# A change to a kernel

A Trainium2 kernel in raw Bass. Each change is traced through the code before it is run; then its result is given, and at the end why.

## The inputs

From the reference program:

~~~python
kernel_name = 'mk_seq_preln_d2_jaxref_r8_d3afc8'
~~~

The reference program's inputs, by name, type and shape:

~~~text
L0_attn_x: float32 [8, 512, 128]
L0_attn_wq: float32 [128, 16, 64]
L0_attn_bq: float32 [16, 64]
L0_attn_wk: float32 [128, 16, 64]
L0_attn_bk: float32 [16, 64]
L0_attn_wv: float32 [128, 16, 64]
L0_attn_bv: float32 [16, 64]
L0_attn_wo: float32 [16, 64, 128]
L0_attn_bo: float32 [128]
L0_ffn_w_gate: float32 [352, 128]
L0_ffn_w_up: float32 [352, 128]
L0_ffn_w_down: float32 [128, 352]
L1_attn_Wq: float32 [128, 16, 8]
L1_attn_Wk: float32 [128, 16, 8]
L1_attn_Wv: float32 [128, 16, 8]
L1_attn_Wout: float32 [16, 8, 128]
L1_ffn_norm_w: float32 [128]
L1_ffn_w1: float32 [512, 128]
L1_ffn_w3: float32 [512, 128]
L1_ffn_w2: float32 [128, 512]
L1_ffn_gate_w: float32 [8, 128]
L1_ffn_a1: float32 [8, 16, 128]
L1_ffn_b1: float32 [8, 512, 16]
L1_ffn_a3: float32 [8, 16, 128]
L1_ffn_b3: float32 [8, 512, 16]
L1_ffn_a2: float32 [8, 16, 512]
L1_ffn_b2: float32 [8, 128, 16]
~~~

## The kernel

This version passes the check below. Parts that the changes do not touch are left out, as marked.

~~~python
from contextlib import ExitStack
import numpy as np
import concourse.bass as bass
# ... lines 4 to 9 stand in the diff
AX = mybir.AxisListType
P = 128
NB, S, D = 8, 512, 128
NT = S // P
HD = 1024
NC0 = HD // P
EPS_LN, EPS_ATT, EPS_RMS = 1e-5, 1e-6, 1e-6
I0 = 352
QB = 16
KT0 = [(0, 128), (128, 128), (256, 96)]
H1, DH = 16, 8
F1, E1, R1 = 512, 8, 16
NF = F1 // P
# ... lines 23 to 27 left out
class Steps:
    def __init__(self, eng, sem, i=0, per=0):
        self.eng, self.sem, self.base, self.n, self.per = eng, sem, (i * per if per else 0), 0, per
    def step(self, ins):
        ins.then_inc(self.sem, 1)
        self.n += 1
        return self.base + self.n
    def wait(self, value=None):
        self.eng.wait_ge(self.sem, self.base + self.n if value is None else value)
# ... lines 37 to 41 left out
def wait_apart(eng, turns, sem, value):
    eng.wait_ge(sem, value)
    eng.sem_inc(turns, 1)
LAST = NB - 1
RING = 4
RING_BANKS = (1, 2, 3, 7)
def is_seq(i, b):
    return isinstance(i, int) and i == b
def wait_if(eng, sem, value):
    if not isinstance(value, int) or value > 0:
        eng.wait_ge(sem, value)
# ... lines 53 to 58 left out
def seq(i):
    return bass.ds(i * S, S)
def tile_of(buf, i, t):
    return buf[:, bass.ds(i * NT + t, 1), :].rearrange("p a d -> p (a d)")
def statistics(nc, g, dve, ch, src, k=0):
    for t in range(NT):
        ch.step(nc.vector.bn_stats(g.st[:, k, t, :], src(t)))
    wait_apart(dve, g.turns_v, ch.sem, ch.base + ch.n)
# ... lines 67 to 70 left out
def apply_norm(nc, g, dve, ch, src, dst, ready, skip=0, k=0):
    dve.wait_ge(g.factor_ready, ready)
    for t in range(NT):
        ch.step(nc.vector.tensor_scalar(dst(t), src(t)[:, skip:D], g.mv[:, k, t, 0:1], g.factor[:, k, t:t + 1], ALU.subtract, ALU.mult))
    ch.wait()
def norm_factor(nc, g, pool, ch, ready, rms=False, k=0):
    wait_apart(pool, g.turns_g, g.stats_ready, ready)
    ch.link(nc.gpsimd.tensor_scalar(g.vare[:], g.mv[:, k, :, 1], EPS_LN, 1.0, ALU.add, ALU.mult))
# ... lines 79 to 82 left out
    ch.link(nc.gpsimd.tensor_tensor(g.vare[:], g.fac1[:], g.fac1[:], ALU.mult))
    ch.link(nc.gpsimd.tensor_tensor(g.vare[:], g.vare[:], g.mv[:, k, :, 1], ALU.mult))
    wait_apart(pool, g.turns_g, ch.sem, ch.base + ch.n)
    ch.link(nc.gpsimd.tensor_scalar(g.vare[:], g.vare[:], EPS_RMS, 1.0, ALU.add, ALU.mult))
    ch.link(nc.gpsimd.tensor_tensor(g.vare[:], g.vare[:], g.mhalf[:], ALU.pow))
    nc.gpsimd.tensor_tensor(g.factor[:, k, :], g.fac1[:], g.vare[:], ALU.mult).then_inc(g.factor_ready, 1)
# ... lines 89 to 110 left out
def attention0(nc, g, w):
    X, XN, xs, xT, PRE, ident = g.X, g.XN, g.xs, g.xT, g.PRE, g.ident
    with ExitStack() as ctx:
        def sb(name, shape, dt=F32):
            return ctx.enter_context(nc.sbuf_tensor(name, shape, dt))
        def sem(name):
            return ctx.enter_context(nc.semaphore(name))
        PS = g.PS
# ... lines 119 to 132 left out
        x0_loaded, x_loaded, w_loaded = sem("x0_loaded"), sem("x_loaded"), sem("a_w_loaded")
        consts, w_ready, dve_setup = sem("a_consts"), sem("a_w_ready"), sem("a_dve_setup")
        dve_norm, normed, staged = sem("a_dve_norm"), sem("a_normed"), sem("a_staged")
        turned, xT_ready, kq_ready, e_ready = sem("a_turned"), sem("a_xT_ready"), sem("a_kq_ready"), sem("a_e_ready")
        elu_ready = sem("a_elu_ready")
        kq_done, g_ready, g_read, ks_ready = sem("a_kq_done"), sem("a_g_ready"), sem("a_g_read"), sem("a_ks_ready")
        kv_steps, av_ready, aw_ready = sem("a_kv_steps"), sem("a_av_ready"), sem("a_aw_ready")
        ln_ready, z_ready, ratio_ready = sem("a_ln_ready"), sem("a_z_ready"), sem("a_ratio_ready")
        out_ready, out_kept = sem("a_out_ready"), sem("a_out_kept")
        w_steps, w_quantised, padded = sem("a_w_steps"), sem("a_w_quantised"), sem("a_padded")
# ... lines 143 to 147 left out
        def _(sp):
# ... lines 149 to 155 left out
            for dst, src in loads:
                sp.dma_start(dst, src).then_inc(w_loaded, 16)
# ... lines 158 to 161 left out
            for dst, src in g.later_loads:
                sp.dma_start(dst, src).then_inc(g.later_loaded, 16)
# ... lines 164 to 166 left out
        def _(pe):
            def turn_x(i):
                pe.wait_ge(staged, i * 16 + 16)
                wait_if(pe, xT_ready, i)
# ... lines 171 to 173 left out
            def k_or_q(i, u):
                if u == 0:
                    pe.wait_ge(xT_ready, i + 1)
                wait_if(pe, kq_done, i * 16 + u + 1 - RING)
                bank = PS[:, RING_BANKS[u % RING], :]
# ... lines 179 to 193 left out
            def output(i, slot, chunks):
# ... lines 195 to 201 left out
                if chunks[-1] == NC0 - 1:
                    ins.then_inc(out_ready, 1)
# ... lines 204 to 222 left out
        def _(act):
            def keep_x(i):
                act.wait_ge(turned, i + 1)
                nc.scalar.activation(xT[:, :], PS[:, 0, :], ACT.Copy).then_inc(xT_ready, 1)
            def log(i, slot, c):
                if c == 0:
                    act.wait_ge(ks_ready, i + 1)
                nc.scalar.activation(Qs[:, slot, c, :], Qs[:, slot, c, :], ACT.Ln, bias=eps_c[:, 0:1], scale=ks[:, c:c + 1]).then_inc(ln_ready, 1)
            def quotient(i, slot, c):
                act.wait_ge(ln_ready, i * NC0 + c + 2)
                nc.scalar.activation(Qs[:, slot, c:c + 2, :], Qs[:, slot, c:c + 2, :], ACT.Exp, bias=lneps[:, 0:1], scale=-1.0).then_inc(z_ready, 1)
# ... lines 234 to 253 left out
        def _(pool):
# ... lines 255 to 258 left out
            def weigh(i):
                pool.wait_ge(av_ready, i + 1)
                wait_if(pool, out_ready, i)
                nc.gpsimd.tensor_tensor(AW[:, :, :], WO[:, :, :], av[:, :].unsqueeze(2).broadcast_to([P, NC0, D]), ALU.mult).then_inc(aw_ready, 1)
            def ratio(i, slot, c):
                wait_apart(pool, g.turns_g, z_ready, i * 4 + c // 2 + 1)
                nc.gpsimd.tensor_scalar(Qs[:, slot, c:c + 2, :], Qs[:, slot, c:c + 2, :], -1.0, 1.0, ALU.mult, ALU.add).then_inc(ratio_ready, 1)
# ... lines 266 to 282 left out
            for r in (2, 5, 8):
                nc.gpsimd.memset(g.ffn_w[:, r, :], 0.0).then_inc(padded, 1)
# ... lines 285 to 290 left out
        def _(dve):
# ... lines 292 to 299 left out
            def key_sums(i):
# ... lines 301 to 304 left out
                nc.vector.tensor_tensor(GV[:, :, :], gps, WVT[:, :, :], ALU.mult).then_inc(g_read, 1)
# ... lines 306 to 313 left out
                nc.vector.tensor_tensor(av[:, :], kv[:, :], rk[:, :], ALU.mult).then_inc(av_ready, 1)
            def keep_output(i):
                dve.wait_ge(out_ready, i + 1)
                nc.vector.tensor_copy(PRE[:, seq(i)], PS[:, 6, :]).then_inc(out_kept, 1)
# ... lines 318 to 345 left out
            nc.vector.tensor_tensor(WK[:], WK[:], wk_row[:], ALU.subtract).then_inc(dve_setup, 1)
            nc.vector.tensor_tensor(WQ[:], WQ[:], wq_row[:], ALU.subtract).then_inc(dve_setup, 1)
# ... lines 348 to 351 left out
            nc.vector.tensor_tensor(WVT[:, :, :], WVT[:, :, :], rk[:, :].unsqueeze(2).broadcast_to([P, NC0, P]), ALU.subtract).then_inc(dve_setup, 1)
# ... lines 353 to 365 left out
class Projection:
    def __init__(self, nc, g, sb, sem):
# ... lines 368 to 372 left out
        self.xT, self.qkf, self.rem = (g.PRE[:, 2 * k * S:2 * (k + 1) * S].rearrange("p (m s) -> p m s", m=2) for k in range(3))
        self.qk_rows = nc.dram_tensor("qk_rows", [2, 2, 2, 51, NPAIR * S], BF16, kind="Internal").ap()
        (self.staged, self.turned, self.xT_ready, self.q_ready, self.k_ready, self.qf_ready, self.kf_ready, self.part1,
         self.part2, self.rem1, self.part3, self.parts_out, self.s_ready, self.max_ready) = (sem("p_" + n) for n in (
             "staged", "turned", "xT_ready", "q_ready", "k_ready", "qf_ready", "kf_ready", "part1", "part2", "rem1",
             "part3", "parts_out", "s_ready", "max_ready"))
        self.rows_in = [sem("p_rows_in%d" % h) for h in range(NHALF)]
# ... lines 380 to 391 left out
    def rows(self, sp, n, slot, h):
# ... lines 393 to 396 left out
        for par in range(2):
            own, heads = slice(64 * par, 64 * par + 51), slice(4 * h, 4 * h + 4)
            for m, dst in enumerate((self.qS[own, slot, heads, :], self.kS[own, slot, heads, :])):
                src = self.qk_rows[slot, m, par].rearrange("r (a s) -> r a s", a=NPAIR)[:, heads, :]
                sp.dma_start(dst, src).then_inc(self.rows_in[h], 16)
# ... lines 402 to 406 left out
    def project(self, pe, i, slot, weight, done):
        pe.wait_ge(self.xT_ready, i + 1)
        self.nc.tensor.matmul(self.g.PS[:, 0, :], weight[:, :], self.xT[:, slot, :], start=True, stop=True).then_inc(done, 1)
    def keep_x(self, act, i, slot):
        act.wait_ge(self.turned, i + 1)
        self.nc.scalar.activation(self.xT[:, slot, :], self.g.PS[:, 0, :], ACT.Copy).then_inc(self.xT_ready, 1)
    def keep(self, act, i, m, done, kept):
# ... lines 414 to 416 left out
        self.nc.scalar.activation(self.qkf[:, m, :], self.g.PS[:, 0, :], ACT.Copy, scale=(DH ** -0.5 if m == 0 else 1.0)).then_inc(kept, 1)
        act.wait_ge(kept, i + 1)
        self.nc.scalar.activation(self.parts[:, m, 0, :], self.qkf[:, m, :], ACT.Copy).then_inc(self.part1, 1)
    def second_part(self, act, i, m):
        act.wait_ge(self.rem1, i * 2 + m + 1)
        self.nc.scalar.activation(self.parts[:, m, 1, :], self.rem[:, m, :], ACT.Copy).then_inc(self.part2, 1)
    def first_rest(self, pool, i, m):
        pool.wait_ge(self.part1, i * 2 + m + 1)
        self.nc.gpsimd.tensor_tensor(self.rem[:, m, :], self.qkf[:, m, :], self.parts[:, m, 0, :], ALU.subtract).then_inc(self.rem1, 1)
    def third_part(self, pool, i, m):
        pool.wait_ge(self.part2, i * 2 + m + 1)
        self.nc.gpsimd.tensor_tensor(self.parts[:, m, 2, :], self.rem[:, m, :], self.parts[:, m, 1, :], ALU.subtract).then_inc(self.part3, 1)
def ffn0(nc, g):
    X, XN, PRE, ident, PS, pr = g.X, g.XN, g.PRE, g.ident, g.PS, g.projection
    with ExitStack() as ctx:
        def sb(name, shape, dt=F32):
            return ctx.enter_context(nc.sbuf_tensor(name, shape, dt))
        def sem(name):
            return ctx.enter_context(nc.semaphore("b_" + name))
# ... lines 436 to 443 left out
        (gelu_ready, staged, turned, att_added, xq_ready, xq_turned, xqT_ready, gate_ready, silu_ready, h_made, hq_ready,
         hq_turned, hqT_ready, down_ready, down_added, xq_steps, h_steps, final_steps, w_turned, w_kept,
         h_rounded, up_ready, rescale_steps, cleared, cleared2, fixed_out, xn_ready, x_rounded, tail_steps,
         out_normed) = (sem(n) for n in (
# ... lines 448 to 458 left out
        def _(sp):
            def stage(i):
                if not is_seq(i, 0):
                    sp.wait_ge(turned, i)
                sp.dma_start(gs[:, :], PRE[:, seq(i)]).then_inc(staged, 16)
# ... lines 464 to 469 left out
            for slot in range(2):
                for m in range(2):
                    for par in range(2):
                        sp.dma_start(pr.qk_rows[slot, m, par, 48:51, :].rearrange("r (a s) -> r a s", a=NPAIR),
                                     pr.fixed[:, m, :].unsqueeze(1).broadcast_to([3, NPAIR, S])).then_inc(fixed_out, 16)
# ... lines 475 to 484 left out
        def _(pe):
# ... lines 486 to 497 left out
            def gate_up(i, half):
                if half == 0:
                    pe.wait_ge(xqT_ready, i + 1)
                if not (half == 0 and is_seq(i, 0)):
                    pe.wait_ge(h_made, i * 2 + half)
# ... lines 503 to 507 left out
            def down(i, half):
                pe.wait_ge(hq_ready, i * 2 + half + 1)
                if not (half == 0 and is_seq(i, 0)):
                    pe.wait_ge(hqT_ready, (i * 2 + half) * 2)
# ... lines 512 to 515 left out
                pe.wait_ge(hqT_ready, (i * 2 + half) * 2 + 2)
# ... lines 517 to 560 left out
        def _(act):
            def keep_xq(i):
                act.wait_ge(xq_turned, i + 1)
                nc.scalar.activation(xqT[:, :], PS[:, 0, :], ACT.Copy).then_inc(xqT_ready, 1)
            def silu(i, half):
                act.wait_ge(gate_ready, i * 2 + half + 1)
                if not (half == 0 and is_seq(i, 0)):
                    act.wait_ge(h_made, i * 2 + half)
                nc.scalar.activation(sg[:, :, :], PS[:, 2:4, 0:I0], ACT.Silu).then_inc(silu_ready, 1)
            def keep_h(i, half):
                act.wait_ge(hq_turned, i * 2 + half + 1)
                if not (half == 0 and is_seq(i, 0)):
                    act.wait_ge(down_ready, i * 2 + half)
                nc.scalar.activation(hqT[:, :, 0:2, :], PS[:, 6:8, 0:2 * P].rearrange("p b (r n) -> p b r n", r=2), ACT.Copy).then_inc(hqT_ready, 1)
                nc.scalar.activation(hqT[0:96, :, 2, :], PS[0:96, 6:8, 2 * P:3 * P], ACT.Copy).then_inc(hqT_ready, 1)
# ... lines 576 to 608 left out
            for part in (slice(0, S), slice(S, NB * S)):
                nc.scalar.activation(PRE[:, part], PRE[:, part], ACT.Gelu_apprx_tanh, bias=g.bo_c[:, 0:1]).then_inc(gelu_ready, 1)
            nc.scalar.preload_act_table_set("silu_and_others")
            act.wait_ge(w_turned, 2)
            nc.scalar.activation(g.wgT[:, :], PS[:, 2, 0:I0], ACT.Copy).then_inc(w_kept, 1)
            nc.scalar.activation(g.wuT[:, :], PS[:, 3, 0:I0], ACT.Copy).then_inc(w_kept, 1)
            nc.scalar.activation(g.wdT[:, 0:2, :], PS[:, 4, 0:2 * P].rearrange("p (r n) -> p r n", r=2), ACT.Copy).then_inc(w_kept, 1)
            nc.scalar.activation(g.wdT[0:96, 2, :], PS[0:96, 4, 2 * P:3 * P], ACT.Copy).then_inc(w_kept, 1)
# ... lines 617 to 624 left out
        def _(pool):
            def factor(n, k):
# ... lines 627 to 632 left out
                wait_apart(pool, g.turns_g, ch.sem, ch.base + ch.n)
                nc.gpsimd.tensor_scalar(shift[:, k, :], shift[:, k, :], -1.0, 1.0, ALU.mult, ALU.mult).then_inc(g.factor_ready, 1)
# ... lines 635 to 640 left out
            def rescale_h(i, half):
                pool.wait_ge(h_rounded, i * 2 + half + 1)
                ch = Steps(pool, rescale_steps, i * 2 + half, 1)
                rescale(nc.gpsimd, ch, hh[:, half, :, :].rearrange("p j (b k) -> p (j b) k", k=QB), q_h[half]).then_inc(hq_ready, 1)
# ... lines 645 to 674 left out
        def _(dve):
            def whole(i):
                return X[:, bass.ds(i * NT, NT), :].rearrange("p a d -> p (a d)")
            def add_att(i):
                dve.wait_ge(turned, i + 1)
                nc.vector.tensor_tensor(whole(i), whole(i), PS[:, 0, :], ALU.add).then_inc(att_added, 1)
# ... lines 681 to 693 left out
            def make_h(i, half):
                dve.wait_ge(up_ready, i * 2 + half + 1)
                dve.wait_ge(silu_ready, i * 2 + half + 1)
                if not is_seq(i, 0):
                    dve.wait_ge(hq_turned, i * 2 + half - 1)
                nc.vector.tensor_tensor(hh[:, half, :, :], sg[:, :, :], PS[:, 4:6, 0:I0], ALU.mult).then_inc(h_made, 1)
            def quantise_h(i, half):
                dve.wait_ge(h_made, i * 2 + half + 1)
                if not is_seq(i, 0):
                    dve.wait_ge(hq_ready, i * 2 + half - 1)
                ch = Steps(dve, h_steps, i * 2 + half, QSTEPS)
                quantise(nc, ch, hh[:, half, :, :].rearrange("p j (b k) -> p (j b) k", k=QB), q_h[half]).then_inc(h_rounded, 1)
                ch.end()
            def add_down(i):
                dve.wait_ge(down_ready, i * 2 + 2)
                nc.vector.tensor_tensor(whole(i), whole(i), PS[:, 1, :], ALU.add).then_inc(down_added, 1)
# ... lines 710 to 744 left out
def ring(n, last=False):
    return (n if last else n + (n >= 14) + (n >= 34)) % 3
def attention1(nc, g):
    X, XN, xs, ident, PS = g.X, g.XN, g.xs, g.ident, g.PS
    with ExitStack() as ctx:
        def sb(name, shape, dt=F32):
            return ctx.enter_context(nc.sbuf_tensor(name, shape, dt))
        def sem(name):
            return ctx.enter_context(nc.semaphore("c_" + name))
        OTs, onT = g.PRE[:, 6 * S:7 * S], g.PRE[:, 7 * S:8 * S]
        halves = sb("halves", [P, 4, P], BF16)
# ... lines 756 to 764 left out
        qS, kS, xT = pr.qS, pr.kS, pr.xT
        turned, xT_ready, q_ready, k_ready, qf_ready, kf_ready, rows_in, s_ready, max_ready = (
            pr.turned, pr.xT_ready, pr.q_ready, pr.k_ready, pr.qf_ready, pr.kf_ready, pr.rows_in, pr.s_ready, pr.max_ready)
        scm = nc.dram_tensor("max_rows", [NHALF, 2, 3, 4 * S], BF16, kind="Internal").ap()
        consts, v_done, v_ready, max_read, max_steps, m_parts, m_turned, m_row = (sem(n) for n in (
            "consts", "v_done", "v_ready", "max_read", "max_steps", "m_parts", "m_turned", "m_row"))
        m_out, m_in = ([sem(n + str(h)) for h in range(NHALF)] for n in ("m_out", "m_in"))
        (exp_ready, masked, pv_ready, ot_kept, ot_turned, rc_ready, o_normed, on_turned, onT_ready,
         att_ready, att_added, norm_steps) = (sem(n) for n in (
# ... lines 774 to 816 left out
        def _(pe):
# ... lines 818 to 836 left out
            def maxima(i, slot, quad, u, ring_pair):
                if u == 0 and quad % 2 == 0:
                    pe.wait_ge(rows_in[quad // 2], i * 64 + 64)
                for n in range(0, len(UNIT_MAX[u]), 2):
                    both = UNIT_MAX[u][n:n + 2]
                    for j, col, k in both:
                        q, key = operands(slot, quad, j)
                        W, bank = (k + 1) * P, PS[:, 1 + 2 * ring_pair + j % 2, :]
# ... lines 845 to 851 left out
            def scores(i, slot, quad, u, ring_pair):
                if u == 0 and quad % 2 == 0:
                    pe.wait_ge(m_in[quad // 2], i * 32 + 32)
                for j, col, k in UNIT_MAX[u]:
                    q, key = operands(slot, quad, j)
                    kt, W = 3 - k, (k + 1) * P
# ... lines 858 to 860 left out
            def weighted_v(i, slot, quad, kts):
# ... lines 862 to 865 left out
                for kt in kts:
                    u0, W = {0: (0, 512), 1: (2, 384), 2: (4, 256), 3: (2, 128)}[kt]
# ... lines 868 to 889 left out
            def project_v(i, slot):
                pe.wait_ge(xT_ready, i + 1)
# ... lines 892 to 1009 left out
        def _(act):
            def keep_v(i, slot):
                act.wait_ge(v_done, i + 1)
                nc.scalar.activation(VA[:, slot, :, :, 0:DH], PS[:, 0, :].rearrange("p (t h e) -> p t h e", t=NT, e=DH), ACT.Copy).then_inc(v_ready, 1)
            def keep_maxima(i, h):
                act.wait_ge(m_turned, i * 2 + h + 1)
                wait_if(act, m_out[h], i * 16)
                nc.scalar.activation(mrow[:, h, :], PS[0:24, 0, :].bitcast(BF16)[:, 0:S], ACT.Copy).then_inc(m_row, 1)
            def keep_ot(i, quad):
                act.wait_ge(pv_ready, i * 4 + quad + 1)
                wait_if(act, ot_turned, i * 4 + quad)
                nc.scalar.activation(OTs[:, :], PS[:, 7, :], ACT.Copy).then_inc(ot_kept, 1)
            def keep_on(i):
                act.wait_ge(on_turned, i + 1)
                nc.scalar.activation(onT[:, :], PS[:, 0, :], ACT.Copy).then_inc(onT_ready, 1)
# ... lines 1025 to 1071 left out
        def _(pool):
# ... lines 1073 to 1076 left out
            def period(i, slot):
                first, last = is_seq(i, 0), is_seq(i, LAST)
                for step, (quad, u) in enumerate(STEPS):
                    wait_apart(pool, g.turns_g, exp_ready, i * 20 + step + 1)
                    banks = PT[:, quad % 2, u, :].rearrange("p (b n) -> p b n", b=4 if u == 4 else 2)
                    for c in ((0, 3 * P) if u in (2, 3) else (0,)):
                        v = banks[:, :, c:c + P]
                        nc.gpsimd.affine_select(out=v, in_=v, pattern=[[0, 4 if u == 4 else 2], [1, P]], compare_op=ALU.is_ge,
                                                fill=0.0, base=0, channel_multiplier=-1).then_inc(masked, 1)
# ... lines 1086 to 1103 left out
        def _(dve):
# ... lines 1105 to 1117 left out
            def split_maxima(i, h):
                dve.wait_ge(max_read, i * 20 + 10 * h + 10)
                ch = Steps(dve, max_steps, i * 2 + h, 3)
                hs = slice(4 * h, 4 * h + 4)
# ... lines 1122 to 1124 left out
                ch.link(nc.vector.tensor_tensor(mr, nm, mp(0), ALU.subtract))
                ch.link(nc.vector.tensor_copy(mp(1), mr))
                nc.vector.tensor_tensor(mp(2), mr, mp(1), ALU.subtract).then_inc(m_parts, 1)
                ch.end()
            def divide(i, quad):
# ... lines 1130 to 1133 left out
                nc.vector.tensor_tensor(on[:, :, 4 * quad:4 * quad + 4, :], ot[:, :, :, 0:DH],
                                        rc[:, :, :].unsqueeze(3).broadcast_to([P, NT, 4, DH]), ALU.mult).then_inc(o_normed, 1)
# ... lines 1136 to 1146 left out
            def period(i, slot):
                first, last = is_seq(i, 0), is_seq(i, LAST)
                for step, (quad, u) in enumerate(STEPS):
# ... lines 1150 to 1161 left out
            nc.vector.tensor_copy(halves[:, :, :], g.halves_f[:, :, :]).then_inc(consts, 1)
            nc.vector.tensor_copy(identb[:, :], ident[:, :]).then_inc(consts, 1)
            for n, (quad, u) in enumerate(STEPS):
# ... lines 1165 to 1169 left out
            add(LAST)
            apply(LAST)
def ffn1(nc, g, out):
    X, XN, xs, ident, PS = g.X, g.XN, g.xs, g.ident, g.PS
    NS = 22
    with ExitStack() as ctx:
        def sb(name, shape, dt=F32):
            return ctx.enter_context(nc.sbuf_tensor(name, shape, dt))
        def sem(name):
# ... lines 1179 to 1185 stand in the diff
        oh = sb("oh", [P, 2, NT, E1])
        ohl = sb("ohl", [P, 2, NT, E1])
        top = sb("top", [P, 2, NT])
        gap, gap_tanh = sb("gap", [P, NT]), sb("gap_tanh", [P, NT])
# ... lines 1190 to 1208 stand in the diff
        def _(sp):
            def stage(i):
                if not is_seq(i, 0):
                    sp.wait_ge(turned, i)
                sp.dma_start(xs[:, :, :], XN[:, bass.ds(i * NT, NT), :]).then_inc(staged, 16)
            def store(i):
                sp.wait_ge(added, i + 1)
                sp.dma_start(out[bass.ds(i, 1), :, :].rearrange("b (t p) d -> p (b t) d", p=P),
                             X[:, bass.ds(i * NT, NT), :]).then_inc(stored, 16)
            stage(0)
            stage(1)
            with sp.Fori(0, NB - 2) as j:
                stage(j + 2)
                store(j)
            store(NB - 2)
            store(LAST)
# ... lines 1225 to 1245 stand in the diff
                tgt = PS[0:NS, 0, :].bitcast(BF16)
                for t in range(NT):
                    ins = nc.tensor.transpose(tgt[:, t * P:(t + 1) * P], sel[:, t, :], identb[:, :])
                ins.then_inc(sel_turned, 1)
            def masks(i, k):
                if k == 0:
# ... lines 1252 to 1286 stand in the diff
                for t in range(NT):
                    ts_ = slice(t * P, (t + 1) * P)
                    for f in range(NF):
                        nc.tensor.matmul(PS[:, 1, ts_], asum[:, f, ts_], g.w2t[:, f, :], start=(f == 0), stop=False)
                    ins = nc.tensor.matmul(PS[:, 1, ts_], cm[:, ts_], g.b2t[:, :], start=False, stop=True)
                ins.then_inc(out_ready, 1)
            def turn(i, slot):
                first, last = is_seq(i, 0), is_seq(i, LAST)
                for n in range(8):
# ... lines 1296 to 1298 left out
                    elif n == 1:
                        if not last:
                            logits(i + 1, 1 - slot)
                            low_rank(i + 1, 1 - slot)
                        if not first:
                            down(i - 1)
                    elif n == 4 and not last:
                        turn_selection(i + 1)
                    elif n in (5, 6) and not last:
# ... lines 1308 to 1328 stand in the diff
            def second_weight(i):
                act.wait_ge(top_ready, i + 1)
                nc.scalar.activation(gap_tanh[:, :], gap[:, :], ACT.Tanh, scale=0.5).then_inc(tanh_ready, 1)
            def keep_selection(i):
                act.wait_ge(sel_turned, i + 1)
# ... lines 1334 to 1340 stand in the diff
                    act.wait_ge(h_ready, i * 8 + n + 1)
                    wait_if(act, act_ready, i * 8 + n - 1)
                    nc.scalar.activation(sg[:, n % 2, :], PS[:, 4 + 2 * (f % 2), :], ACT.Silu).then_inc(silu_ready, 1)
                    if last:
                        continue
                    if n == 0:
# ... lines 1347 to 1352 stand in the diff
                        keep_selection(i + 1)
                    elif n in (5, 6):
# ... lines 1355 to 1363 stand in the diff
                keep_mask(0, 0, k)
            in_pairs(act, turn)
        @block.gpsimd
        def _(pool):
# ... lines 1368 to 1377 stand in the diff
            four = [P, NT, E1, E1]
            def rank_experts(i):
                dve.wait_ge(lg_ready, i + 1)
                ch = Steps(dve, rank_steps, i, 9)
                mine, other = lg[:, :, :].unsqueeze(3).broadcast_to(four), lg[:, :, :].unsqueeze(2).broadcast_to(four)
                b4, s4 = (b[:, :, :].rearrange("p t (e o) -> p t e o", o=E1) for b in (beats, same))
                ch.step(nc.vector.tensor_tensor(b4, other, mine, ALU.is_gt))
                ch.link(nc.vector.tensor_tensor(s4, other, mine, ALU.is_equal))
                ch.link(nc.vector.tensor_tensor(same[:, :, :], same[:, :, :], g.before[:, :].unsqueeze(1).broadcast_to([P, NT, 64]), ALU.mult))
# ... lines 1387 to 1390 left out
                ch.link(nc.vector.tensor_tensor(ohl[:, :, :, :], oh[:, :, :, :], lg[:, :, :].unsqueeze(1).broadcast_to([P, 2, NT, E1]), ALU.mult))
                ch.link(nc.vector.tensor_reduce(top[:, :, :], ohl[:, :, :, :], AX.X, ALU.add))
                ch.end()
                nc.vector.tensor_tensor(gap[:, :], top[:, 1, :], top[:, 0, :], ALU.subtract).then_inc(top_ready, 1)
            def select(i):
                ch = Steps(dve, weight_steps, i, 8)
                ch.step(nc.vector.tensor_copy(sel[:, :, 0:E1], oh[:, 0, :, :]))
                ch.step(nc.vector.tensor_tensor(sel[:, :, E1:2 * E1], oh[:, 1, :, :], oh[:, 0, :, :], ALU.subtract))
                dve.wait_ge(tanh_ready, i + 1)
                ch.step(nc.vector.tensor_scalar(wt[:, 0, :], gap_tanh[:, :], -0.5, 0.5, ALU.mult, ALU.add))
                ch.link(nc.vector.tensor_scalar(wt[:, 1, :], gap_tanh[:, :], 0.5, 0.5, ALU.mult, ALU.add))
                part = lambda k: sel[:, :, 16 + k:20 + k:3].rearrange("p t s -> p s t")
                ch.link(nc.vector.tensor_copy(part(0), wt[:, :, :]))
                ch.link(nc.vector.tensor_tensor(wrem[:, :, :], wt[:, :, :], part(0), ALU.subtract))
                ch.link(nc.vector.tensor_copy(part(1), wrem[:, :, :]))
# ... lines 1406 to 1421 stand in the diff
                Xb = X[:, bass.ds(i * NT, NT), :].rearrange("p a d -> p (a d)")
                dve.wait_ge(out_ready, i + 1)
                nc.vector.tensor_tensor(Xb, Xb, PS[:, 1, :], ALU.add).then_inc(added, 1)
            def turn(i, slot):
                first, last = is_seq(i, 0), is_seq(i, LAST)
# ... lines 1427 to 1449 stand in the diff
    with ExitStack() as ctx:
        def sb(name, shape, dt=F32):
            return ctx.enter_context(nc.sbuf_tensor(name + "_sb", shape, dt))
        def sem(name):
            return ctx.enter_context(nc.semaphore(name))
        g = Shared()
        g.PS = ctx.enter_context(nc.psum_tensor("PS", [P, 8, 512], F32))
        g.X = sb("X", [P, NB * NT, D])
        g.XN = sb("XN", [P, (NB + 1) * NT, D])
        g.xs = sb("xs", [P, NT, D])
        g.xT = sb("xT", [P, S])
        g.st, g.mv, g.factor = sb("st", [P, 2, NT, 6]), sb("mv", [P, 2, NT, 2]), sb("factor", [P, 2, NT])
        g.fac1, g.vare, g.mhalf = (sb(n, [P, NT]) for n in ("fac1", "vare", "mhalf"))
# ... lines 1463 to 1479 stand in the diff
            (g.a1t, w["a1t"]), (g.a3t, w["a3t"]), (g.b2t, w["b2t"]), (g.gwt, w["gwt"]), (g.before, w["rank_h"]), (g.spread_f, w["spread_h"]))]
        g.later_loads += [(g.bo_c[:], w["bo0"])]
        for r, (k0, kn) in enumerate(KT0):
            g.later_loads += [(g.ffn_w[0:kn, r, :], w["wg"][k0:k0 + kn, :]), (g.ffn_w[0:kn, 3 + r, :], w["wu"][k0:k0 + kn, :]),
                              (g.ffn_w[:, 6 + r, 0:kn], w["wd"][:, k0:k0 + kn])]
        g.later_loaded = sem("later_loaded")
        g.turns_v, g.turns_g, g.turns_s = sem("turns_v"), sem("turns_g"), sem("turns_s")
        g.stats_ready, g.factor_ready = sem("stats_ready"), sem("factor_ready")
        g.pool_steps_a, g.pool_steps_b, g.pool_steps_c = (sem("pool_steps_" + n) for n in "abc")
        attention0(nc, g, w)
        with ExitStack() as operands:
            def operand(name, shape, dt=F32):
                return operands.enter_context(nc.sbuf_tensor(name, shape, dt))
            g.projection = Projection(nc, g, operand, sem)
# ... lines 1494 to 1499 stand in the diff
    g = {k: np.asarray(v) for k, v in a.items()}
    f = {}
    f["x"] = c(g["L0_attn_x"])
    f["wq0"] = c(g["L0_attn_wq"].reshape(D, HD))
    f["wk0"] = c(g["L0_attn_wk"].reshape(D, HD))
    f["wv0t"] = c(g["L0_attn_wv"].reshape(D, NC0, P).transpose(2, 1, 0))
    f["bq0"] = c(g["L0_attn_bq"].reshape(1, HD))
    f["bk0"] = c(g["L0_attn_bk"].reshape(1, HD))
    f["bv0t"] = c(g["L0_attn_bv"].reshape(NC0, P).T)
    f["wo0"] = c(g["L0_attn_wo"].reshape(NC0, P, D).transpose(1, 0, 2))
    f["bo0"] = c(g["L0_attn_bo"].reshape(D, 1))
    f["wg"], f["wu"], f["wd"] = (c(g["L0_ffn_" + n]) for n in ("w_gate", "w_up", "w_down"))
    perm = lambda m: c(m.reshape(D, H1 // 2, 2, DH).transpose(0, 2, 3, 1).reshape(D, P))
    f["wq1"], f["wk1"] = perm(g["L1_attn_Wq"]), perm(g["L1_attn_Wk"])
    f["wv1"] = c(g["L1_attn_Wv"].reshape(D, P))
    f["wout1"] = c(g["L1_attn_Wout"].reshape(P, D))
    f["norm_w"] = c(g["L1_ffn_norm_w"].reshape(D, 1))
    f["w1t"], f["w3t"] = c(g["L1_ffn_w1"].T), c(g["L1_ffn_w3"].T)
    f["w2t"] = c(g["L1_ffn_w2"].reshape(D, NF, P).transpose(2, 1, 0))
    f["gwt"] = c(g["L1_ffn_gate_w"].T)
    f["a1t"], f["a3t"] = (c(g["L1_ffn_" + n].reshape(P, D).T) for n in ("a1", "a3"))
    f["b1t"], f["b3t"] = (c(g["L1_ffn_" + n].transpose(0, 2, 1).reshape(P, F1)) for n in ("b1", "b3"))
    f["a2t"] = c(g["L1_ffn_a2"].reshape(P, NF, P).transpose(2, 1, 0))
    f["b2t"] = c(g["L1_ffn_b2"].transpose(0, 2, 1).reshape(P, D))
# ... lines 1524 to 1528 left out
    e, o = np.arange(E1)[:, None], np.arange(E1)[None, :]
    f["rank_h"] = np.broadcast_to((o < e).astype(np.float32).reshape(1, 64), (P, 64)).copy()
    sp = np.zeros((22, 4, P), np.float32)
    for ee in range(E1):
# ... lines 1533 to 1538 left out
_OUT = ("out_0_dram", (NB, S, D))
def kernel(**inputs):
# ... lines 1541 to 1544 left out
    for name, a in layout(inputs).items():
        arrays[f"in_{name}_dram"] = a
        args[name] = nc.dram_tensor(f"in_{name}_dram", a.shape, mybir.dt.from_np(a.dtype), kind="ExternalInput").ap()
# ... lines 1548 to 1551 left out
~~~

## The check

Each version is built for the chip and then run in the instruction-level simulator with its race detector on. The run must end, and the outputs must be finite and agree with the reference within bounds. A version can fail by a data race, a semaphore race, a deadlock, NaN or inf, wrong values, a read of memory that it has not written, or a refusal by the build. The simulator fills memory that was never written with NaN and refuses most reads of bytes that still belong to an earlier tile.

## Change 1, to the kernel above

~~~diff
--- before.py
+++ after.py
@@ -4,6 +4,7 @@
 from concourse import mybir
 F32 = mybir.dt.float32
 BF16 = mybir.dt.bfloat16
+F32R = mybir.dt.float32r
 I32 = mybir.dt.int32
 ALU = mybir.AluOpType
 ACT = mybir.ActivationFunctionType
@@ -1179,7 +1180,7 @@
             return ctx.enter_context(nc.semaphore("d_" + name))
         identb = sb("identb_d", [P, P], BF16)
         spread = sb("spread", [NS, 4, P], BF16)
-        xT = sb("xT_d", [P, 2, S])
+        xTh, xTl = sb("xTh_d", [P, 2, S], F32R), sb("xTl_d", [P, 2, S], F32R)
         lg = sb("lg", [P, NT, E1])
         beats, same = sb("beats", [P, NT, E1 * E1]), sb("same", [P, NT, E1 * E1])
         rank = sb("rank", [P, NT, E1])
@@ -1190,19 +1191,29 @@
         wt, wrem = sb("wt", [P, 2, NT]), sb("wrem", [P, 2, NT])
         sel = sb("sel", [P, NT, NS], BF16)
         selT = sb("selT", [NS, S], BF16)
-        M = sb("M", [P, 2, 4, S])
-        um = sb("um", [P, 2, 2, 2, S])
+        M, W = sb("M", [P, 2, 2, S], BF16), sb("W", [P, 2, 2, S])
+        uh, ul = sb("uh", [P, 2, S]), sb("ul", [P, 2, S])
+        umh, uml = sb("umh", [P, 2, 2, 2, S], F32R), sb("uml", [P, 2, 2, 2, S], F32R)
         sg = sb("sg_d", [P, 2, S])
-        acts = sb("acts", [P, 2, NF, S])
+        acts = g.PRE[:, :].rearrange("p (s f n) -> p s f n", s=2, f=NF)
         asum = sb("asum", [P, NF, S])
         cm, cd = sb("cm", [P, S]), sb("cd", [P, S])
+        def half(name, shape):
+            return sb(name, shape, F32R)
+        (w1h, w1l), (w3h, w3l), (b1h, b1l), (b3h, b3l) = ((half(n + "h", [P, F1]), half(n + "l", [P, F1])) for n in ("w1", "w3", "b1", "b3"))
+        (a1h, a1l), (a3h, a3l) = ((half(n + "h", [P, P]), half(n + "l", [P, P])) for n in ("a1", "a3"))
+        gwh, gwl = half("gwh", [P, E1]), half("gwl", [P, E1])
+        split = [(g.gwt, gwh, gwl), (g.a1t, a1h, a1l), (g.a3t, a3h, a3l), (g.w1t, w1h, w1l), (g.w3t, w3h, w3l), (g.b1t, b1h, b1l),
+                 (g.b3t, b3h, b3l)]
         (setup, staged, turned, xT_ready, logits_ready, lg_ready, top_ready, tanh_ready, sel_ready, sel_turned, selT_ready,
-         u_ready, m_ready, m_kept, um_ready, h_ready, silu_ready, act_ready, weighted, asum_ready, c_ready, cm_steps,
-         cm_ready, out_ready, added, rank_steps, weight_steps, stored) = (sem(n) for n in (
+         u_ready, m_ready, m_kept, umh_ready, h_ready, silu_ready, act_ready, weighted, asum_ready, c_ready, cm_steps,
+         cm_ready, out_ready, added, rank_steps, weight_steps, stored, xTl_ready, uh_ready, ul_ready, uml_ready,
+         const_high, const_low) = (sem(n) for n in (
              "setup", "staged", "turned", "xT_ready", "logits_ready", "lg_ready", "top_ready", "tanh_ready", "sel_ready",
-             "sel_turned", "selT_ready", "u_ready", "m_ready", "m_kept", "um_ready", "h_ready", "silu_ready", "act_ready",
+             "sel_turned", "selT_ready", "u_ready", "m_ready", "m_kept", "umh_ready", "h_ready", "silu_ready", "act_ready",
              "weighted", "asum_ready", "c_ready", "cm_steps", "cm_ready", "out_ready", "added", "rank_steps",
-             "weight_steps", "stored"))
+             "weight_steps", "stored", "xTl_ready", "uh_ready", "ul_ready", "uml_ready", "const_high", "const_low"))
+        MASK_BANKS = (1, 0, 2, 3)
         block = ctx.enter_context(nc.Block())
         STEPS = [(0, 0), (1, 0), (0, 1), (1, 1), (2, 0), (3, 0), (2, 1), (3, 1)]
         @block.sync
@@ -1225,21 +1236,30 @@
             sp.wait_ge(stored, 16 * NB)
         @block.tensor
         def _(pe):
+            def halves(bank, weight, high, low, start, stop, skip=False):
+                nc.tensor.matmul(bank, weight[0], low, start=start, stop=False, skip_group_check=skip)
+                nc.tensor.matmul(bank, weight[0], high, start=False, stop=False, skip_group_check=skip)
+                return nc.tensor.matmul(bank, weight[1], high, start=False, stop=stop, skip_group_check=skip)
             def turn_x(i):
                 pe.wait_ge(staged, i * 16 + 16)
-                wait_if(pe, cm_ready, i - 1)
+                wait_if(pe, uml_ready, i * 2)
                 for t in range(NT):
                     ins = nc.tensor.transpose(PS[:, 0, t * P:(t + 1) * P], xs[:, t, :], ident[:])
                 ins.then_inc(turned, 1)
             def logits(i, slot):
                 pe.wait_ge(xT_ready, i + 1)
+                pe.wait_ge(xTl_ready, i + 1)
                 for t in range(NT):
-                    ins = nc.tensor.matmul(PS[:, 0, t * E1:(t + 1) * E1], xT[:, slot, t * P:(t + 1) * P], g.gwt[:, :], start=True, stop=True)
+                    dst, ts_ = PS[:, 0, t * E1:(t + 1) * E1], slice(t * P, (t + 1) * P)
+                    nc.tensor.matmul(dst, xTl[:, slot, ts_], gwh[:, :], start=True, stop=False)
+                    nc.tensor.matmul(dst, xTh[:, slot, ts_], gwh[:, :], start=False, stop=False)
+                    ins = nc.tensor.matmul(dst, xTh[:, slot, ts_], gwl[:, :], start=False, stop=True)
                 ins.then_inc(logits_ready, 1)
             def low_rank(i, slot):
-                wait_if(pe, um_ready, i * 4)
-                nc.tensor.matmul(PS[:, 2, :], g.a1t[:, :], xT[:, slot, :], start=True, stop=True)
-                nc.tensor.matmul(PS[:, 3, :], g.a3t[:, :], xT[:, slot, :], start=True, stop=True).then_inc(u_ready, 1)
+                wait_if(pe, cm_ready, i - 1)
+                for m, weight in enumerate(((a1h, a1l), (a3h, a3l))):
+                    ins = halves(PS[:, 2 + m, :], [a[:, :] for a in weight], xTh[:, slot, :], xTl[:, slot, :], True, True)
+                ins.then_inc(u_ready, 1)
             def turn_selection(i):
                 pe.wait_ge(sel_ready, i + 1)
                 pe.wait_ge(lg_ready, i + 1)
@@ -1252,35 +1272,35 @@
                     pe.wait_ge(selT_ready, i + 1)
                     wait_if(pe, added, i - 1)
                 elif k >= 2:
-                    pe.wait_ge(m_kept, i * 4 + k - 1)
-                nc.tensor.matmul(PS[:, 1 - k % 2, :], spread[:, k, :], selT[:, :], start=True, stop=True).then_inc(m_ready, 1)
+                    pe.wait_ge(uh_ready, i + 1)
+                    pe.wait_ge(ul_ready, i + 1)
+                nc.tensor.matmul(PS[:, MASK_BANKS[k], :], spread[:, k, :], selT[:, :], start=True, stop=True).then_inc(m_ready, 1)
             def hidden(i, slot, n):
                 f, s = STEPS[n]
                 fs, b = slice(f * P, (f + 1) * P), 4 + 2 * (f % 2)
                 if s == 0:
                     wait_if(pe, act_ready, i * 8 + n - 1)
-                    for m, (base, low) in enumerate(((g.w1t, g.b1t), (g.w3t, g.b3t))):
-                        nc.tensor.matmul(PS[:, b + m, :], base[:, fs], xT[:, slot, :], start=True, stop=False)
+                    for m, (base, low) in enumerate((((w1h, w1l), (b1h, b1l)), ((w3h, w3l), (b3h, b3l)))):
+                        halves(PS[:, b + m, :], [a[:, fs] for a in base], xTh[:, slot, :], xTl[:, slot, :], True, False)
                         if m == 0 and n == 0:
-                            pe.wait_ge(um_ready, i * 4 + 4)
-                        ins = nc.tensor.matmul(PS[:, b + m, :], low[:, fs], um[:, slot, m, 0, :], start=False, stop=True)
+                            pe.wait_ge(umh_ready, i * 2 + 2)
+                            pe.wait_ge(uml_ready, i * 2 + 2)
+                        ins = halves(PS[:, b + m, :], [a[:, fs] for a in low], umh[:, slot, m, 0, :], uml[:, slot, m, 0, :], False, True)
                 else:
                     pe.wait_ge(act_ready, i * 8 + n - 1)
-                    for m, low in enumerate((g.b1t, g.b3t)):
-                        ins = nc.tensor.matmul(PS[:, b + m, :], low[:, fs], um[:, slot, m, 1, :], start=False, stop=True,
-                                               skip_group_check=True)
+                    for m, low in enumerate(((b1h, b1l), (b3h, b3l))):
+                        ins = halves(PS[:, b + m, :], [a[:, fs] for a in low], umh[:, slot, m, 1, :], uml[:, slot, m, 1, :],
+                                     False, True, skip=True)
                 ins.then_inc(h_ready, 1)
             def down_low_rank(i):
                 for f in range(NF):
                     pe.wait_ge(asum_ready, i * 4 + f + 1)
-                    if f == 0 and is_seq(i, LAST):
-                        pe.wait_ge(added, i)
-                    elif f == 0:
+                    if f == 0 and not is_seq(i, LAST):
                         pe.wait_ge(m_kept, i * 4 + 7)
-                    nc.tensor.matmul(PS[:, 1, :], g.a2t[:, f, :], asum[:, f, :], start=(f == 0), stop=(f == NF - 1))
+                    nc.tensor.matmul(PS[:, 2, :], g.a2t[:, f, :], asum[:, f, :], start=(f == 0), stop=(f == NF - 1))
                     if f == 0 and not is_seq(i, LAST):
                         pe.wait_ge(m_kept, i * 4 + 8)
-                    ins = nc.tensor.matmul(PS[:, 0, :], g.a2t[:, f, :], acts[:, 1, f, :], start=(f == 0), stop=(f == NF - 1))
+                    ins = nc.tensor.matmul(PS[:, 3, :], g.a2t[:, f, :], acts[:, 1, f, :], start=(f == 0), stop=(f == NF - 1))
                 ins.then_inc(c_ready, 1)
             def down(i):
                 pe.wait_ge(cm_ready, i + 1)
@@ -1308,21 +1328,27 @@
                         masks(i + 1, 2 * n - 10)
                         masks(i + 1, 2 * n - 9)
                 down_low_rank(i)
-            pe.wait_ge(setup, 5)
+            pe.wait_ge(setup, 2)
             turn_x(0)
+            pe.wait_ge(const_low, 3)
             logits(0, 0)
             low_rank(0, 0)
             turn_selection(0)
             for k in range(4):
                 masks(0, k)
             pe.wait_ge(m_kept, 4)
+            pe.wait_ge(const_low, len(split))
             in_pairs(pe, turn)
             down(LAST)
         @block.scalar
         def _(act):
             def keep_x(i, slot):
                 act.wait_ge(turned, i + 1)
-                nc.scalar.activation(xT[:, slot, :], PS[:, 0, :], ACT.Copy, scale=g.norm_w[:, 0:1]).then_inc(xT_ready, 1)
+                nc.scalar.activation(xTh[:, slot, :], PS[:, 0, :], ACT.Copy, scale=g.norm_w[:, 0:1]).then_inc(xT_ready, 1)
+            def keep_u(i):
+                act.wait_ge(u_ready, i + 1)
+                wait_if(act, umh_ready, i * 2)
+                nc.scalar.activation(uh[:, :, :].bitcast(F32R), PS[:, 2:4, :], ACT.Copy, scale=2.0).then_inc(uh_ready, 1)
             def keep_logits(i):
                 act.wait_ge(logits_ready, i + 1)
                 nc.scalar.activation(lg[:, :, :], PS[:, 0, 0:NT * E1].rearrange("p (t e) -> p t e", e=E1), ACT.Copy).then_inc(lg_ready, 1)
@@ -1334,7 +1360,7 @@
                 nc.scalar.activation(selT[:, :], PS[0:NS, 0, :].bitcast(BF16)[:, 0:S], ACT.Copy).then_inc(selT_ready, 1)
             def keep_mask(i, slot, k):
                 act.wait_ge(m_ready, i * 4 + k + 1)
-                nc.scalar.activation(M[:, slot, k, :], PS[:, 1 - k % 2, :], ACT.Copy).then_inc(m_kept, 1)
+                nc.scalar.activation((M if k < 2 else W)[:, slot, k % 2, :], PS[:, MASK_BANKS[k], :], ACT.Copy).then_inc(m_kept, 1)
             def turn(i, slot):
                 first, last = is_seq(i, 0), is_seq(i, LAST)
                 for n, (f, s) in enumerate(STEPS):
@@ -1347,6 +1373,7 @@
                         keep_x(i + 1, 1 - slot)
                     elif n == 1:
                         keep_logits(i + 1)
+                        keep_u(i + 1)
                     elif n == 2:
                         second_weight(i + 1)
                     elif n == 4:
@@ -1355,9 +1382,13 @@
                         keep_mask(i + 1, 1 - slot, 2 * n - 10)
                         keep_mask(i + 1, 1 - slot, 2 * n - 9)
             nc.scalar.preload_act_table_set("silu_and_others")
-            act.wait_ge(setup, 5)
+            for whole, high, low in split[0:3]:
+                nc.scalar.activation(high[:], whole[:], ACT.Copy).then_inc(const_high, 1)
             keep_x(0, 0)
+            for whole, high, low in split[3:]:
+                nc.scalar.activation(high[:], whole[:], ACT.Copy).then_inc(const_high, 1)
             keep_logits(0)
+            keep_u(0)
             second_weight(0)
             keep_selection(0)
             for k in range(4):
@@ -1368,10 +1399,13 @@
             def turn(i, slot):
                 for n, (f, s) in enumerate(STEPS):
                     pool.wait_ge(act_ready, i * 8 + n + 1)
-                    nc.gpsimd.tensor_tensor(acts[:, s, f, :], acts[:, s, f, :], M[:, slot, 2 + s, :], ALU.mult).then_inc(weighted, 1)
+                    nc.gpsimd.tensor_tensor(acts[:, s, f, :], acts[:, s, f, :], W[:, slot, s, :], ALU.mult).then_inc(weighted, 1)
                     if s == 1:
                         pool.wait_ge(weighted, i * 8 + n + 1)
                         nc.gpsimd.tensor_tensor(asum[:, f, :], acts[:, 0, f, :], acts[:, 1, f, :], ALU.add).then_inc(asum_ready, 1)
+            for n, (whole, high, low) in enumerate(split):
+                pool.wait_ge(const_high, n + 1)
+                nc.gpsimd.tensor_tensor(low[:], whole[:], high[:].bitcast(F32), ALU.subtract).then_inc(const_low, 1)
             in_pairs(pool, turn)
         @block.vector
         def _(dve):
@@ -1406,16 +1440,29 @@
                 ch.link(nc.vector.tensor_tensor(part(2), wrem[:, :, :], part(1), ALU.subtract))
                 ch.end()
                 dve.sem_inc(sel_ready, 1)
-            def mask_u(i, slot):
-                dve.wait_ge(u_ready, i + 1)
-                for k in range(2):
-                    dve.wait_ge(m_kept, i * 4 + k + 1)
-                    for m in range(2):
-                        nc.vector.tensor_tensor(um[:, slot, m, k, :], M[:, slot, k, :], PS[:, 2 + m, :], ALU.mult).then_inc(um_ready, 1)
+            def keep_x_low(i, slot):
+                dve.wait_ge(xT_ready, i + 1)
+                nc.vector.scalar_tensor_tensor(out=xTl[:, slot, :], in0=PS[:, 0, :], scalar=g.norm_w[:, 0:1], in1=xTh[:, slot, :].bitcast(F32),
+                                               op0=ALU.mult, op1=ALU.subtract).then_inc(xTl_ready, 1)
+            def keep_u_low(i):
+                dve.wait_ge(uh_ready, i + 1)
+                wait_if(dve, uml_ready, i * 2)
+                nc.vector.scalar_tensor_tensor(out=ul[:, :, :], in0=PS[:, 2:4, :], scalar=2.0, in1=uh[:, :, :],
+                                               op0=ALU.mult, op1=ALU.subtract).then_inc(ul_ready, 1)
+            def mask_bank(k):
+                return PS[:, MASK_BANKS[k], :].unsqueeze(1).broadcast_to([P, 2, S])
+            def mask_u_high(i, slot, k):
+                dve.wait_ge(m_ready, i * 4 + k + 1)
+                nc.vector.tensor_tensor(umh[:, slot, :, k, :], uh[:, :, :], mask_bank(k), ALU.mult).then_inc(umh_ready, 1)
+            def mask_u_low(i, slot, k):
+                dve.wait_ge(ul_ready, i + 1)
+                dve.wait_ge(m_ready, i * 4 + k + 1)
+                nc.vector.tensor_tensor(uml[:, slot, :, k, :], ul[:, :, :], mask_bank(k), ALU.mult).then_inc(uml_ready, 1)
             def mask_c(i, slot):
                 dve.wait_ge(c_ready, i + 1)
-                nc.vector.tensor_tensor(cm[:, :], M[:, slot, 0, :], PS[:, 1, :], ALU.mult).then_inc(cm_steps, 1)
-                nc.vector.tensor_tensor(cd[:, :], M[:, slot, 1, :], PS[:, 0, :], ALU.mult).then_inc(cm_steps, 1)
+                for dst, k, bank in ((cm, 0, 2), (cd, 1, 3)):
+                    nc.vector.scalar_tensor_tensor(out=dst[:, :], in0=M[:, slot, k, :], scalar=2.0, in1=PS[:, bank, :],
+                                                   op0=ALU.mult, op1=ALU.mult).then_inc(cm_steps, 1)
                 dve.wait_ge(cm_steps, i * 2 + 2)
                 nc.vector.tensor_tensor(cm[:, :], cm[:, :], cd[:, :], ALU.add).then_inc(cm_ready, 1)
             def add_out(i):
@@ -1427,23 +1474,32 @@
                 for n, (f, s) in enumerate(STEPS):
                     dve.wait_ge(silu_ready, i * 8 + n + 1)
                     nc.vector.tensor_tensor(acts[:, s, f, :], sg[:, n % 2, :], PS[:, 5 + 2 * (f % 2), :], ALU.mult).then_inc(act_ready, 1)
-                    if n == 1:
+                    if n == 0 and not last:
+                        keep_x_low(i + 1, 1 - slot)
+                    elif n == 1:
                         if not last:
                             rank_experts(i + 1)
+                            keep_u_low(i + 1)
                         if not first:
                             add_out(i - 1)
                     elif n == 2 and not last:
                         select(i + 1)
-                    elif n == 6 and not last:
-                        mask_u(i + 1, 1 - slot)
+                    elif n == 5 and not last:
+                        mask_u_high(i + 1, 1 - slot, 0)
+                    elif n == 7 and not last:
+                        mask_u_low(i + 1, 1 - slot, 0)
+                        mask_u_high(i + 1, 1 - slot, 1)
+                        mask_u_low(i + 1, 1 - slot, 1)
                 mask_c(i, slot)
             nc.vector.tensor_copy(identb[:, :], ident[:, :]).then_inc(setup, 1)
             nc.vector.tensor_copy(spread[:, :, :], g.spread_f[:, :, :]).then_inc(setup, 1)
-            for b in (g.b1t, g.b3t, g.b2t):
-                nc.vector.tensor_scalar(b[:, :], b[:, :], 2.0, None, ALU.mult).then_inc(setup, 1)
+            keep_x_low(0, 0)
             rank_experts(0)
+            keep_u_low(0)
             select(0)
-            mask_u(0, 0)
+            for k in range(2):
+                mask_u_high(0, 0, k)
+                mask_u_low(0, 0, k)
             in_pairs(dve, turn)
             add_out(LAST)
 def build(nc, **w):
@@ -1463,17 +1519,20 @@
         g.ident = sb("ident", [P, P])
         g.PRE = sb("PRE", [P, NB * S])
         g.bo_c = sb("bo_c", [P, 1])
-        g.ffn_w = sb("ffn_w", [P, 9, D])
-        g.wgT, g.wuT = sb("wgT", [P, I0]), sb("wuT", [P, I0])
-        g.wdT = sb("wdT", [P, 3, D])
-        g.wq1, g.wk1, g.wv1, g.wout1 = (sb(n, [P, P]) for n in ("wq1", "wk1", "wv1", "wout1"))
-        g.halves_f = sb("halves_f", [P, 4, P])
         g.norm_w = sb("norm_w", [P, 1])
         g.w1t, g.w3t, g.b1t, g.b3t = (sb(n, [P, F1]) for n in ("w1t", "w3t", "b1t", "b3t"))
         g.w2t, g.a2t = sb("w2t", [P, NF, P]), sb("a2t", [P, NF, P])
         g.a1t, g.a3t, g.b2t = (sb(n, [P, P]) for n in ("a1t", "a3t", "b2t"))
         g.gwt, g.before = sb("gwt", [P, E1]), sb("before", [P, 64])
         g.spread_f = sb("spread_f", [22, 4, P])
+        early = ExitStack()
+        def until_ffn1(name, shape, dt=F32):
+            return early.enter_context(nc.sbuf_tensor(name + "_sb", shape, dt))
+        g.ffn_w = until_ffn1("ffn_w", [P, 9, D])
+        g.wgT, g.wuT = until_ffn1("wgT", [P, I0]), until_ffn1("wuT", [P, I0])
+        g.wdT = until_ffn1("wdT", [P, 3, D])
+        g.wq1, g.wk1, g.wv1, g.wout1 = (until_ffn1(n, [P, P]) for n in ("wq1", "wk1", "wv1", "wout1"))
+        g.halves_f = until_ffn1("halves_f", [P, 4, P])
         g.later_loads = [(d_[:], s_) for d_, s_ in (
             (g.wq1, w["wq1"]), (g.wk1, w["wk1"]), (g.wv1, w["wv1"]), (g.wout1, w["wout1"]), (g.halves_f, w["halves_h"]), (g.norm_w, w["norm_w"]),
             (g.w1t, w["w1t"]), (g.w3t, w["w3t"]), (g.b1t, w["b1t"]), (g.b3t, w["b3t"]), (g.w2t, w["w2t"]), (g.a2t, w["a2t"]),
@@ -1494,6 +1553,7 @@
             g.VA = operand("VA", [P, 2, NT, H1, 32])
             ffn0(nc, g)
             attention1(nc, g)
+        early.close()
         ffn1(nc, g, w["out"])
 def layout(a):
     c = np.ascontiguousarray
~~~

### Trace

1. The hunks, in diff order:
   - F32R is added.
   - `xT` becomes `xTh`/`xTl`. `M` becomes bf16 with k 0 and 1, `W` holds k 2 and 3, and `uh`, `ul`, `umh`, `uml` are new.
   - `acts` moves onto `g.PRE`. Split weights and new semaphores are added, and `MASK_BANKS = (1, 0, 2, 3)`.
   - PE: `halves`, and changed waits in `turn_x`, `logits`, `low_rank`, `masks`, `hidden` and `down_low_rank` (now banks 2 and 3). `setup` drops from 5 to 2.
   - ACT: `keep_u`, the split copies, and the `keep_mask` targets.
   - Pool: `W`, and the low halves.
   - DVE: `keep_x_low`, `keep_u_low`, `mask_u_high`, `mask_u_low`, `mask_c`. The doubling of b1t, b3t and b2t is gone.
   - `build`: the early tensors go in an `ExitStack` closed before `ffn1`.

2. Arithmetic. Is the factor 2 lost with the doubling loop? `keep_u` uses `scale=2.0` and `keep_u_low` uses `scalar=2.0`, which replaces doubled b1t and b3t. `mask_c` multiplies by 2.0, which replaces doubled b2t. The three products (low·high, high·high, high·low) drop only low·low. Masks k 0 and 1 come from `oh` and from a difference of `oh`, values 0 and ±1, so bf16 `M` is exact. The weights in `W` stay F32. The values hold.

3. Setup. DVE increments `setup` twice, and PE waits for 2. Pool waits `const_high` n+1 and then increments `const_low`; `split` has 7 entries. PE waits 3 before `logits(0, 0)`, which covers gw, a1 and a3, and 7 before `in_pairs`. ACT writes the first three highs, then `keep_x(0, 0)`, then four more. Pool's order is the same list, so each low follows its own high. No cycle appears.

4. Space. `PRE` is 8·512 = 4096 floats, and 2·4·512 = 4096, so `acts` fits exactly. The large ffn1 tensors are roughly 100 KiB, the globals left after `early.close()` roughly 72 KiB, which is well under 208 KiB. The stacks close in nesting order.

5. Operands. `scalar_tensor_tensor` in `keep_x_low`, `keep_u_low` and `mask_c` takes one PSUM and one SBUF tensor, and `mask_u_high` takes `uh` and one PSUM bank. The Trainium skill's page "PSUM — Partial Sum Buffer" allows VectorE at most one PSUM tensor input, and that is kept. Pool touches SBUF only. Both operands of each split matmul are F32R, written as F32R.

6. Bank 0. `turn_x(0)` writes it, ACT reads it, and `xT_ready` becomes 1. DVE `keep_x_low` reads after `xT_ready` >= 1, and `logits` waits for both `xT_ready` and `xTl_ready`. `turn_selection` waits `lg_ready`, and mask k=1 follows `selT_ready`. `turn_x(1)` waits `uml_ready` >= 2, and PE has waited `m_kept` 4 at the start. Later, `down_low_rank(i)` waits `m_kept` i*4+8, which covers all masks of i+1. The writes are ordered.

7. Banks 2 and 3. `low_rank(i+1)` waits `cm_ready` >= i, so `mask_c(i-1)` has read them. For i=0 the wait is skipped, and the start's `m_kept` 4 covers it. Masks 2 and 3 wait `uh_ready` and `ul_ready`. `down_low_rank(i)` waits `m_kept` i*4+7 for bank 2 and i*4+8 for bank 3. For LAST (7), `down(6)` at n == 1 has already waited `cm_ready` 7. These banks close.

8. Bank 1 at the end. The removed line is `pe.wait_ge(added, i)` for LAST. Can `down(LAST)` overwrite bank 1 while `add_out(6)` reads it? `down(7)` waits `cm_ready` 8. DVE issues `add_out(6)` at n=1 of turn(7), before six further products and `mask_c(7)`. The skill's page "VectorE: DVE Perf Modes" says the next op starts only when the pipe empties, apart from the unheld case it describes. `add_out(6)` reads early in a long sequence, and the final add follows a `cm_steps` wait. This is thin but plausibly ordered.

9. Buffers across turns. `uh` is single. `keep_u(i+1)` waits `umh_ready` (i+1)*2, and the second `mask_u_high` follows `mask_u_low`, which waits `ul_ready`; so `keep_u_low` has also read `uh`. `ul` waits `uml_ready`. `M[1-slot]` is rewritten after PE's `low_rank` wait on `cm_ready`, and `W` after PE's `asum_ready` waits. None is overwritten early.

10. Deadlock, turn(0). `turn_x(1)` needs `uml_ready` 2, given by the prologue. DVE n=0 waits `xT_ready` 2, given by ACT after its n=0 silu. DVE n=1 waits `lg_ready` and `uh_ready`, both from ACT n=1 after PE's `logits` and `low_rank`. At n=5 PE gives `m_ready` 5 and 6, and DVE's two waits on them follow its own product. No cycle. Lines 1296 to 1298 are left out, so the exact place of `hidden` is not visible.

11. Simultaneous readers of a mask bank. Before, DVE's `mask_u` waited `m_kept` and read `M` in SBUF; ACT alone read the mask bank. Now ACT has `act.wait_ge(m_ready, i * 4 + k + 1)` and reads `PS[:, MASK_BANKS[k], :]`. DVE has `dve.wait_ge(m_ready, i * 4 + k + 1)` and reads the same bank through `mask_bank(k)`. For i=0, k=0, both pass at `m_ready` = 1 and read bank 1, all 128 partitions, 2 KiB each.

12. Does any line separate them? `mask_u_high` waits on neither `m_kept` nor any other ACT increment after the copy, and `keep_mask` waits on nothing from DVE. In the prologue ACT reaches `keep_mask(0, 0, 0)` right after `keep_selection(0)`, and DVE is already waiting after `select(0)`. In a middle turn both reach it at n=5: `m_ready` 17 for i+1=4. For k=1, bank 0, the prologue again leaves ACT and DVE free to meet. By contrast `keep_x_low` and `keep_u_low` wait for ACT's `xT_ready` and `uh_ready` on their shared banks.

13. Is a read against a read harmless? By bytes, yes. But "PSUM — Partial Sum Buffer" states that ScalarE read with VectorE read on one bank and quadrant raises `PSUM_COLLISION` and colliding readers mostly get wrong data. Whether the detector reports two reads is not shown.

14. Weighing. Values, space, operands and semaphore cycles close. Step 8 is a weaker ordering. Step 11 is an unordered pair on one bank, met in the prologue on nearly any schedule. The likely first failure is a PSUM bank conflict between `keep_mask` and `mask_u_high`; if the detector counts only pairs with a write, the version would pass.

Verdict before the run: it fails with a data race (chance of passing: 45 in 100).

### Result

The version failed with a data race.

~~~text
PsumBankConflict: PSUM bank conflict (core 0): Activation READ(PS) and the earlier DVE READ(PS) both use PSUM bank 1, partitions 0-31, and nothing orders them: the earlier instruction is DVE instruction #1234 and engine Activation is only synchronized with DVE instructions through #1233.
Prior Instruction I-9695 : DVE TensorTensor wait:S[d_m_ready]>=1 out=[dt.float32r@umh_set:[[4096, 128], [1024, 2], [1, 512]]] in=[dt.float32@uh_set:[[1024, 128], [1, 1024]], dt.float32@PS_set+512:[[4096, 128], [0, 2], [1, 512]]] op=AluOpType.mult  update:S[d_umh_ready]++1
Current Instruction I-9252 : ACT Activation wait:S[d_m_ready]>=1 out=[dt.bfloat16@M_set:[[2048, 128], [1, 512]]] in=[dt.float32@PS_set+512:[[4096, 128], [1, 512]], 0, 1, 0] func=ActivationFunctionType.Copy  update:S[d_m_kept]++1
~~~

## Trying a fix

Steps 11 and 12 found it. Activation's read of `PS` bank 1 is `keep_mask`; DVE #1234, out=`umh`, is `mask_u_high`. Both carry `d_m_ready`>=1. The wait on `m_ready` in `mask_u_high` must become one on `m_kept`, which also orders bank 0 and the following `mask_u_low`.

~~~diff
--- before.py
+++ after.py
@@ -1453,5 +1453,5 @@
                 return PS[:, MASK_BANKS[k], :].unsqueeze(1).broadcast_to([P, 2, S])
             def mask_u_high(i, slot, k):
-                dve.wait_ge(m_ready, i * 4 + k + 1)
+                dve.wait_ge(m_kept, i * 4 + k + 1)
                 nc.vector.tensor_tensor(umh[:, slot, :, k, :], uh[:, :, :], mask_bank(k), ALU.mult).then_inc(umh_ready, 1)
             def mask_u_low(i, slot, k):
~~~

`m_kept` at i*4+k+1 follows both PE's mask write and ACT's read, so DVE reads alone. Each `mask_u_low` comes later on DVE. At n=5 ACT needs only its fifth-step silu and PE's mask, and DVE's own product already required that silu, so no cycle is added. `turn_x` still waits `uml_ready` before reusing bank 0. The remaining risks are the ordering in step 8, left-out lines and values that the first failure kept from running. Chance of passing: 82 in 100.

The patched version passed the check.

The run confirms the one-line cure under the check; the patched version was not run on a chip. It orders DVE's product after ACT's copy; that nothing ordered the two was the fault. The `m_ready` wait left in `mask_u_low` orders nothing that the wait of the `mask_u_high` before it does not already order. The forecast's "fifth-step silu" is the one at n=5, the sixth entry of `STEPS`.

## Why change 1 failed

The deciding rule, applied in the message, is that two engines on one PSUM bank and partition quadrant need an order even when both only read. Before the change DVE took masks k=0 and 1 from `M` in SBUF after `m_kept`, so ACT alone read those masks in PSUM.

A chip would be harmed when the reads overlap, with the error and the wrong data that step 13 cites. This kernel on a chip: not run.

The trace in hindsight. The trace's forecast was right, and its cause is the real one: step 11 found the pair and step 12 showed that no line separates them.

Step 10 is false in "DVE's two waits on them". In turn(0) of the failing version there are four waits on `m_ready` 5 and 6: one for 5 at n=5, then 5, 6 and 6 at n=7. No cycle follows from this.

Step 13 left open whether two reads are reported; the message settles that they are.

Step 8 called its ordering of `add_out(6)` before `down(LAST)` thin. Those lines stand in the patched version, which passed, and `down(LAST)` still waits `cm_ready` 8, which DVE gives after `add_out(6)`.

Step 2's mask values rest on left-out lines that fill `oh` and the spread matrix.

To carry over. When a change makes a second engine read a PSUM bank that another engine also reads, in the same partition quadrant, check that one read is ordered after the other's completion, by a direct wait or through a chain of waits. A shared wait on the producer orders neither read against the other.
